# A change to a kernel

A Trainium2 kernel in raw Bass for eight cores. Each change is traced through the code before it is run; then its result is given, and at the end why.

## The inputs

From the reference program:

~~~python
kernel_name = 'mk_seq_postln_d1_jaxref_1024_518ee9'
def setup_inputs(seed: int = 0):
    np.random.seed(seed)
    _w = jnp.asarray
    def _L0_attn_setup():
        import jax, jax.numpy as jnp
        import numpy as np
        GAMMA = 0.9
        SCALE_BASE = 512.0
        def _xpos(x, downscale=False):
            B, L, D = x.shape
            half = D // 2
            scale_vec = (jnp.arange(0, D, 2, dtype=jnp.float32) + 0.4 * D) / (1.4 * D)
            power = jnp.arange(L, dtype=jnp.float32) / SCALE_BASE
            scale = scale_vec[None, :] ** power[:, None]
            if downscale:
                scale = 1.0 / scale
            inv_freq = 1.0 / 10000.0 ** (jnp.arange(half, dtype=jnp.float32) / half)
            sinusoid = jnp.arange(L, dtype=jnp.float32)[:, None] * inv_freq[None, :]
            sin = jnp.repeat(jnp.sin(sinusoid) * scale, 2, axis=-1)
            cos = jnp.repeat(jnp.cos(sinusoid) * scale, 2, axis=-1)
            x_even = x[..., 0::2]
            x_odd = x[..., 1::2]
            rot = jnp.stack((-x_odd, x_even), axis=-1).reshape(x.shape)
            return x * cos + rot * sin
        def _get_D(seq_len):
            n = jnp.arange(seq_len, dtype=jnp.float32)[:, None]
            m = jnp.arange(seq_len, dtype=jnp.float32)[None, :]
            D = GAMMA ** jnp.abs(n - m)
            return D
        key = jax.random.key(seed)
        k1, k2, k3, k4 = jax.random.split(key, 4)
        B, L, H, Dh = (8, 2048, 1024, 1024)
        X = jax.random.normal(k1, (B, L, H), dtype=jnp.float32)
        W_Q = jax.random.normal(k2, (H, Dh), dtype=jnp.float32) / H
        W_K = jax.random.normal(k3, (H, Dh), dtype=jnp.float32) / H
        W_V = jax.random.normal(k4, (H, Dh), dtype=jnp.float32) / H
        return {'X': X, 'W_Q': W_Q, 'W_K': W_K, 'W_V': W_V}
    _L0_attn_in = _L0_attn_setup()
    def _L0_ffn_setup():
        import jax, jax.numpy as jnp
        import numpy as np
        D_MODEL = 1024
        D_FF = 4096
        NUM_EXPERTS = 8
        TOP_K = 2
        BATCH = 4
        SEQ = 2048
        key = jax.random.key(seed)
        ks = jax.random.split(key, 8)
        s = 0.02
        x = jax.random.normal(ks[0], (BATCH, SEQ, D_MODEL), dtype=jnp.float32)
        router_w = jax.random.normal(ks[1], (D_MODEL, NUM_EXPERTS), dtype=jnp.float32) * s
        router_b = jnp.zeros((NUM_EXPERTS,), dtype=jnp.float32)
        W1 = jax.random.normal(ks[2], (NUM_EXPERTS, D_MODEL, D_FF), dtype=jnp.float32) * s
        b1 = jnp.zeros((NUM_EXPERTS, D_FF), dtype=jnp.float32)
        W2 = jax.random.normal(ks[3], (NUM_EXPERTS, D_FF, D_MODEL), dtype=jnp.float32) * s
        b2 = jnp.zeros((NUM_EXPERTS, D_MODEL), dtype=jnp.float32)
        return {'x': x, 'router_w': router_w, 'router_b': router_b, 'W1': W1, 'b1': b1, 'W2': W2, 'b2': b2}
    _L0_ffn_in = _L0_ffn_setup()
    _d = {
        "L0_attn_X": _L0_attn_in["X"],
        "L0_attn_W_Q": _L0_attn_in["W_Q"],
        "L0_attn_W_K": _L0_attn_in["W_K"],
        "L0_attn_W_V": _L0_attn_in["W_V"],
        "L0_ffn_router_w": _L0_ffn_in["router_w"],
        "L0_ffn_router_b": _L0_ffn_in["router_b"],
        "L0_ffn_W1": _L0_ffn_in["W1"],
        "L0_ffn_b1": _L0_ffn_in["b1"],
        "L0_ffn_W2": _L0_ffn_in["W2"],
        "L0_ffn_b2": _L0_ffn_in["b2"],
    }
    _x0 = _d["L0_attn_X"]
    _d["L0_attn_X"] = jax.random.normal(jax.random.fold_in(jax.random.key(seed), 1), (8, 4096, 1024), dtype=_x0.dtype)
    del _x0
    return _d
~~~

## The kernel

This version passes the check below. Parts that the changes do not touch are left out, as marked.

~~~python
import contextlib
import itertools
import numpy as np
import ml_dtypes
import concourse.bass as bass
import concourse.mybir as mybir
from concourse.bass_utils import run_bass_kernel_spmd
F32 = mybir.dt.float32
BF16 = mybir.dt.bfloat16
I32 = mybir.dt.int32
U32 = mybir.dt.uint32
AF = mybir.ActivationFunctionType
ALU = mybir.AluOpType
AX = mybir.AxisListType.X
L = 4096
D = 1024
DC = 8
TC = 32
NQ = 32
DFF = 4096
FC = 32
NE = 8
BAND = 384
GW = 2 * BAND + 128
TT = 256
NTILE = 2 * L // TT + NE - 1
SEG = L
NSLOT = NE * SEG + TT
FAR = 1048576.0
K_IOTA, K_THR, K_TILE, K_BASE, K_COL, K_TOK, K_ONE = 0, 8, 23, 62, 70, 72, 104
K_ALL = 112
GAMMA = 0.9
EPS = 1e-5
# ... lines 34 to 51 left out
    part = np.arange(128, dtype=np.float32)[:, None]
# ... lines 53 to 61 left out
def win_chunks(t):
    return max(0, t - BAND // 128), min(TC, t + 1 + BAND // 128)
class Steps:
    def __init__(self):
        self.n = 0
    def up(self):
        self.n += 1
        return self.n
def build():
    nc = bass.Bass("TRN2", target_bir_lowering=False)
    xt = nc.dram_tensor("xt", [D, L], F32, kind="ExternalInput").ap()
    xtok = nc.dram_tensor("xtok", [L, D], F32, kind="ExternalInput").ap()
    wq_d = nc.dram_tensor("wq", [128, DC * D], F32, kind="ExternalInput").ap()
    wk_d = nc.dram_tensor("wk", [4 * 128, 2048], F32, kind="ExternalInput").ap()
    wv_d = nc.dram_tensor("wv", [2 * 128, 4096], F32, kind="ExternalInput").ap()
    cq_d = nc.dram_tensor("cq", [512, L], F32, kind="ExternalInput").ap()
    sq_d = nc.dram_tensor("sq", [512, L], F32, kind="ExternalInput").ap()
    ck_d = nc.dram_tensor("ck", [512, L], F32, kind="ExternalInput").ap()
    sk_d = nc.dram_tensor("sk", [512, L], F32, kind="ExternalInput").ap()
    g_d = nc.dram_tensor("gband", [128, GW], F32, kind="ExternalInput").ap()
    sm_d = nc.dram_tensor("small", [128, 384], BF16, kind="ExternalInput").ap()
    k_d = nc.dram_tensor("consts", [128, K_ALL], F32, kind="ExternalInput").ap()
    empty_d = nc.dram_tensor("empty", [NSLOT, 4], I32, kind="ExternalInput").ap()
    rw_d = nc.dram_tensor("rw", [D, NE], F32, kind="ExternalInput").ap()
    rbb_d = nc.dram_tensor("rbb", [128, NE], F32, kind="ExternalInput").ap()
    wa_d = [nc.dram_tensor(f"wa{j}", [NE * 128, 2048], F32, kind="ExternalInput").ap() for j in range(4)]
    wf_d = [None] + [nc.dram_tensor(f"wf{j}", [NE * 128, 8192], F32, kind="ExternalInput").ap() for j in range(1, 8)]
    b1_d = nc.dram_tensor("b1", [NE * 128, FC], F32, kind="ExternalInput").ap()
    b2_d = nc.dram_tensor("b2", [NE, D], F32, kind="ExternalInput").ap()
    out_d = nc.dram_tensor("out", [L, D], F32, kind="ExternalOutput").ap()
    x2k_d = nc.dram_tensor("x2k_s", [L, D], BF16, kind="Internal").ap()
    slot_d = nc.dram_tensor("slot_s", [NSLOT, 4], I32, kind="Internal").ap()
    SB_BASE = 18432
    SB_LIMIT = 229376 - 256
    class Bump:
        def __init__(self, base):
            self.off = base
        def sb(self, name, shape, dtype):
            self.off = (self.off + 31) & ~31
            t = nc.alloc_sbuf_tensor_at(name, shape, dtype, offset=self.off)
            self.off += int(np.prod(shape[1:])) * (2 if dtype == BF16 else 4)
            assert self.off <= SB_LIMIT, (name, self.off)
            return t
    P = Bump(SB_BASE)
# ... lines 106 to 139 left out
    wix_s = P.sb("wix_s", [128, NTILE], I32)
# ... lines 141 to 146 left out
    A = Bump(persist_end)
# ... lines 148 to 150 left out
    Z = Bump(kv_end)
# ... lines 152 to 159 left out
    Z = Bump(kv_end)
# ... lines 161 to 171 left out
    rsc_s = Z.sb("rsc_s", [128, 1024], F32)
    pb_s = Z.sb("pb_s", [128, GW], BF16)
    pt_s = Z.sb("pt_s", [128, 7 * 128], BF16)
    g_s = Z.sb("g_s", [128, GW], F32)
    xr_s = [Z.sb(f"xr{i}", [128, D], F32) for i in range(2)]
    Z = Bump(persist_end)
    w2_s = [Z.sb(f"w2g{g}", [128, 8192], BF16) for g in range(4)]
    w1_s = [Z.sb(f"w1g{g}", [128, 8192], BF16) for g in range(4)]
    assert Z.off == kv_end
    xg_s = [Z.sb(f"xg{i}", [128, 2 * D], BF16) for i in range(3)]
    ag_s = Z.sb("ag_s", [128, 2 * D], F32)
    h_s = Z.sb("h_s", [128, FC * TT], BF16)
    xT_s = [Z.sb(f"xT{i}", [128, DC * TT], BF16) for i in range(2)]
    b2_s = Z.sb("b2_s", [128, D], F32)
    yv_s = Z.sb("yv_s", [128, 2 * D], F32)
    on_s = Z.sb("on_s", [128, 2 * D], F32)
    psA = nc.alloc_psum_tensor("psA", [128, 1024], F32)
    psA2 = nc.alloc_psum_tensor("psA2", [128, 1024], F32)
    psB = nc.alloc_psum_tensor("psB", [128, 1024], F32)
    psT = nc.alloc_psum_tensor("psT", [128, 1024], BF16)
    psC = nc.alloc_psum_tensor("psC", [128, 512], F32)
    stack = contextlib.ExitStack()
    sem = lambda name: stack.enter_context(nc.semaphore(name))
    with stack:
# ... lines 196 to 246 left out
        slix0_done = sem("slix0_done")
        zero_done = sem("zero_done")
        sl_ld = [sem(f"sl_ld{i}") for i in range(5)]
        xg_ld = [sem(f"xg_ld{i}") for i in range(3)]
        b1_ld = [sem(f"b1_ld{i}") for i in range(2)]
        b2_ld = sem("b2_ld")
        wa_ld = [sem(f"wa_ld{k}") for k in range(4)]
        w1_ld = [sem(f"w1_ld{g}") for g in range(4)]
        w2_ld = [sem(f"w2_ld{g}") for g in range(4)]
        ag_ld = sem("ag_ld")
        xT_ps = sem("xT_ps")
        xT_cp = sem("xT_cp")
        h_ps = sem("h_ps")
        h_done = sem("h_done")
        y_ps = sem("y_ps")
        w2_half = sem("w2_half")
        ab_done = sem("ab_done")
        yv_done = sem("yv_done")
# ... lines 265 to 269 left out
        def kv_order(tb):
            idx = range(4 * tb, 4 * tb + 4)
            if tb in (0, 7):
                return [("k", i) for i in idx] + [("v", i) for i in idx]
            return [(kind, i) for i in idx for kind in ("k", "v")]
        def sp_kv(e):
            for idx in range(32):
# ... lines 277 to 280 left out
                if idx == 0:
                    e.wait_ge(xsl_ld[0], 16)
                e.dma_start(out=cs_s[sl][:, 0:512], in_=ck_d[row, col]).then_inc(cs_ld[sl], 16)
                e.dma_start(out=cs_s[sl][:, 512:1024], in_=sk_d[row, col]).then_inc(cs_ld[sl], 16)
                if idx == 8:
                    e.dma_start(out=sm_s[:], in_=sm_d).then_inc(pre_ld, 16)
# ... lines 287 to 289 left out
        def sp_turns(e, t):
            sl = t % 2
            tok = slice(t * 128, (t + 1) * 128)
            if t >= 2:
                e.wait_ge(q_rot, 2 * (t - 1))
            e.dma_start(out=cqs_s[sl][:].rearrange("p (c n) -> p c n", n=128),
                        in_=cq_d.rearrange("(c p) n -> p c n", p=128)[:, :, tok]).then_inc(cqs_ld[sl], 16)
            e.dma_start(out=sqs_s[sl][:].rearrange("p (c n) -> p c n", n=128),
                        in_=sq_d.rearrange("(c p) n -> p c n", p=128)[:, :, tok]).then_inc(cqs_ld[sl], 16)
        def sp_rows(e, t):
            if t >= 2:
                e.wait_ge(v1_add, t - 1)
            e.dma_start(out=xr_s[t % 2][:], in_=xtok[t * 128:(t + 1) * 128, :]).then_inc(xr_ld[t % 2], 16)
# ... lines 303 to 323 left out
        def _(e):
            sp_kv(e)
            sp_attention(e)
            e.wait_ge(out_wr, 32 * NTILE)
        def pool_slab(e, tb):
            if tb >= 2:
                e.wait_ge(v_ps, 4 * (tb - 1))
                e.wait_ge(k_ps, 8 * (tb - 1))
            e.dma_start(out=xsl_s[tb % 2][:].rearrange("p (c n) -> p c n", n=512),
                        in_=xt.rearrange("(c p) n -> p c n", p=128)[:, :, tb * 512:(tb + 1) * 512]
                        ).then_inc(xsl_ld[tb % 2], 16)
        def pool_kv(e):
            pool_slab(e, 0)
            for i in range(4):
                e.dma_start(out=wk_s[i][:], in_=wk_d[i * 128:(i + 1) * 128, :]).then_inc(wk_ld[i], 16)
            for i in range(2):
                e.dma_start(out=wv_s[i][:], in_=wv_d[i * 128:(i + 1) * 128, :]).then_inc(wv_ld[i], 16)
            pool_slab(e, 1)
            e.dma_start(out=rwb_s[:].rearrange("p (c e) -> p c e", e=NE),
                        in_=rw_d.rearrange("(c p) e -> p c e", p=128)).then_inc(rw_ld, 16)
            for tb in range(2, 8):
                pool_slab(e, tb)
        bound = {}
        def pool_tile_load(e, t):
            if t >= 2:
                e.wait_ge(q_ps, t - 1)
            e.dma_start(out=xq_s[t % 2][:].rearrange("p (c n) -> p c n", n=128),
                        in_=xt.rearrange("(c p) n -> p c n", p=128)[:, :, t * 128:(t + 1) * 128]
                        ).then_inc(xq_ld[t % 2], 16)
        def pool_scatter(e, u):
            sl = u % 4
            e.wait_ge(si_done, u + 1)
            e.wait_ge(pay_done, u + 1)
            if u == 0:
                e.wait_ge(empty_wr, 16)
            for k in range(2):
                e.indirect_dma_start(slot_d, bass.IndirectOffsetOnAxis(si_s[sl][:, k:k + 1], 0),
                                     pay_s[sl][:, 4 * k:4 * k + 4], None).then_inc(slot_wr[sl], 16)
        def pool_attention(e):
# ... lines 363 to 368 left out
            for t in range(NQ + 3):
# ... lines 370 to 373 left out
                for g in range(3):
                    k = t - (8 * g + 12)
                    if 0 <= k < 4:
                        e.wait_ge(pv_ps, 8 * g + 11)
                        part = slice(k * 2048, (k + 1) * 2048)
                        if g == 0:
                            e.dma_start(out=w1_s[0][:, part], in_=wa_d[k][0:128, :]).then_inc(wa_ld[k], 16)
                        else:
                            e.dma_start(out=w1_s[g][:, part], in_=wf_d[g][0:128, part]).then_inc(w1_ld[g], 16)
                if t == NQ - 1:
                    e.wait_ge(q_ps, NQ)
                    for i in range(3):
                        z = e.memset(xg_s[i][:], 0.0)
                    z.then_inc(zero_done, 1)
                    e.wait_ge(s_ps, 4 * NQ)
                    for g in range(2):
                        e.dma_start(out=w2_s[g][:], in_=wf_d[4 + g][0:128, :]).then_inc(w2_ld[g], 16)
        def pool_slots(e, i):
            if i >= 5:
                e.wait_ge(out_wr, 32 * (i - 4))
            for h in range(2):
                at = slix0_s[:, h:h + 1] if i == 0 else slix_s[:, 2 * i + h:2 * i + h + 1]
                e.indirect_dma_start(sl_s[i % 5][:, 4 * h:4 * h + 4], None, slot_d,
                                     bass.IndirectOffsetOnAxis(at, 0)
                                     ).then_inc(sl_ld[i % 5], 16)
        def pool_tokens(e, i):
            e.wait_ge(sl_ld[i % 5], 32 * (i // 5 + 1))
            if i >= 3:
                e.wait_ge(xT_ps, 2 * (i - 2))
                e.wait_ge(ag_fill, 2 * (i - 2))
            for h in range(2):
                e.indirect_dma_start(xg_s[i % 3][:, h * D:(h + 1) * D], None, x2k_d,
                                     bass.IndirectOffsetOnAxis(sl_s[i % 5][:, 4 * h:4 * h + 1], 0),
                                     bounds_check=bound["token"], oob_is_err=False).then_inc(xg_ld[i % 3], 16)
        def pool_first_bias(e, i):
            if i >= 2:
                e.wait_ge(h_done, FC * (i - 1))
            e.indirect_dma_start(b1_s[i % 2][:], None, b1_d, bass.IndirectOffsetOnAxis(bix_s[:, i:i + 1], 0),
                                 bounds_check=bound["weight"], oob_is_err=False).then_inc(b1_ld[i % 2], 16)
        def pool_second_bias(e, i):
            if i >= 1:
                e.wait_ge(ab_done, 2 * i)
            e.indirect_dma_start(b2_s[:], None, b2_d, bass.IndirectOffsetOnAxis(eix_s[:, i:i + 1], 0),
                                 bounds_check=bound["expert"], oob_is_err=False).then_inc(b2_ld, 16)
        def pool_w1_quarter(e, i, k):
            e.wait_ge(h_ps, 16 * (i - 1) + k + 1)
            e.indirect_dma_start(w1_s[0][:, k * 2048:(k + 1) * 2048], None, wa_d[k],
                                 bass.IndirectOffsetOnAxis(wix_s[:, i:i + 1], 0),
                                 bounds_check=bound["weight"], oob_is_err=False).then_inc(wa_ld[k], 16)
        def pool_w1(e, i, g):
            e.wait_ge(h_ps, 16 * (i - 1) + 4 * g + 4)
            e.indirect_dma_start(w1_s[g][:], None, wf_d[g], bass.IndirectOffsetOnAxis(wix_s[:, i:i + 1], 0),
                                 bounds_check=bound["weight"], oob_is_err=False).then_inc(w1_ld[g], 16)
        def pool_w2(e, i, g):
            if g % 2 == 0:
                e.wait_ge(w2_half, 2 * (i - 1) + g // 2 + 1)
            else:
                e.wait_ge(y_ps, 4 * (i - 1) + g + 1)
            e.indirect_dma_start(w2_s[g][:], None, wf_d[4 + g], bass.IndirectOffsetOnAxis(wix_s[:, i:i + 1], 0),
                                 bounds_check=bound["weight"], oob_is_err=False).then_inc(w2_ld[g], 16)
        def pool_rows_out(e, i, h):
            e.wait_ge(out_done, 2 * i + h + 1)
            e.indirect_dma_start(out_d, bass.IndirectOffsetOnAxis(sl_s[i % 5][:, 4 * h:4 * h + 1], 0),
                                 on_s[:, h * D:(h + 1) * D], None,
                                 bounds_check=bound["token"], oob_is_err=False).then_inc(out_wr, 16)
        def pool_sums_in(e, i):
            if i >= 1:
                e.wait_ge(out_wr, 32 * i)
            for h in range(2):
                e.wait_ge(ag_fill, 2 * i + h + 1)
                e.indirect_dma_start(ag_s[:, h * D:(h + 1) * D], None, out_d,
                                     bass.IndirectOffsetOnAxis(sl_s[i % 5][:, 4 * h + 2:4 * h + 3], 0),
                                     bounds_check=bound["token"], oob_is_err=False).then_inc(ag_ld, 16)
        def pool_experts(e):
            e.wait_ge(slix0_done, 2)
# ... lines 449 to 452 left out
            e.wait_ge(zero_done, 1)
            bound["token"] = e.to_reg(L - 1)
            bound["weight"] = e.to_reg(NE * 128 - 1)
            bound["expert"] = e.to_reg(NE - 1)
            pool_slots(e, 0)
            pool_tokens(e, 0)
            e.wait_ge(slix_done, 2)
            pool_slots(e, 1)
            e.wait_ge(map_done, 3)
            pool_first_bias(e, 0)
            pool_tokens(e, 1)
            pool_slots(e, 2)
            e.wait_ge(pv_ps, NQ)
            e.dma_start(out=w1_s[3][:], in_=wf_d[3][0:128, :]).then_inc(w1_ld[3], 16)
            for g in range(2, 4):
                e.dma_start(out=w2_s[g][:], in_=wf_d[4 + g][0:128, :]).then_inc(w2_ld[g], 16)
            for i in range(NTILE):
                more = i + 1 < NTILE
                if i >= 1:
                    pool_w2(e, i, 3)
                if i + 2 < NTILE:
                    pool_tokens(e, i + 2)
                if more:
                    pool_first_bias(e, i + 1)
                    for k in range(4):
                        pool_w1_quarter(e, i + 1, k)
                if i >= 1:
                    pool_rows_out(e, i - 1, 0)
                    pool_rows_out(e, i - 1, 1)
                if more:
                    pool_w1(e, i + 1, 1)
                pool_second_bias(e, i)
                pool_sums_in(e, i)
                if more:
                    pool_w1(e, i + 1, 2)
                    pool_w1(e, i + 1, 3)
                if i + 3 < NTILE:
                    pool_slots(e, i + 3)
                if more:
                    for g in range(3):
                        pool_w2(e, i + 1, g)
            pool_rows_out(e, NTILE - 1, 0)
            pool_rows_out(e, NTILE - 1, 1)
        @block.gpsimd
        def _(e):
            pool_kv(e)
            pool_attention(e)
            pool_experts(e)
# ... lines 501 to 529 left out
        def pe_kv(e):
            for tb in range(8):
                e.wait_ge(xsl_ld[tb % 2], 16 * (tb // 2 + 1))
                for kind, idx in kv_order(tb):
                    if kind == "k":
                        pe_key(e, idx)
                    else:
                        pe_value(e, idx)
# ... lines 538 to 553 left out
        def pe_probs_transpose(e, t):
            lo, hi = win_chunks(t)
            e.wait_ge(pb_done, t + 1)
            if t == 0:
                e.wait_ge(pre_ld, 48)
            if t >= 2:
                e.wait_ge(x2t_cp, t - 1 if t < NQ - 1 else NQ - 1)
            for i in range(hi - lo):
                tr = e.transpose(psT[:, i * 128:(i + 1) * 128], pb_s[:, i * 128:(i + 1) * 128], id_s)
            tr.then_inc(pt_ps, 1)
        def pe_pv(e, t):
            lo, hi = win_chunks(t)
            e.wait_ge(q_free, min(t + 3, NQ))
            e.wait_ge(pt_cp, t + 1)
            for i in range(hi - lo):
                for nb in range(2):
                    mm = e.matmul(psB[:, nb * 512:(nb + 1) * 512], pt_s[:, i * 128:(i + 1) * 128],
                                  v_s[lo + i][:, nb * 512:(nb + 1) * 512],
                                  start=(i == 0), stop=(i == hi - lo - 1))
            mm.then_inc(pv_ps, 1)
# ... lines 574 to 590 left out
        def pe_x2_transpose(e, t):
            e.wait_ge(x2k_done, t + 1)
            e.wait_ge(pt_cp, min(t + 2, NQ) if t != NQ - 2 else NQ - 1)
            for c in range(DC):
                tr = e.transpose(psT[:, c * 128:(c + 1) * 128], x2k_t[t % 2][:, c * 128:(c + 1) * 128], id_s)
            tr.then_inc(x2_ps, 1)
        def pe_rank(e, u):
            e.wait_ge(oh_done, u + 1)
            e.wait_ge(lg_up, u + 1)
            if u >= 1:
                e.wait_ge(base_up, u)
            e.matmul(psC[:, 8:16], below_s, ohb_s[u % 4][:], start=True, stop=True)
            e.matmul(psC[:, 16:24], every_s, ohb_s[u % 4][:], start=True, stop=True).then_inc(rank_ps, 1)
        def pe_router(e, u):
            e.wait_ge(x2t_cp, u + 1)
            if u == 0:
                e.wait_ge(rw_ld, 16)
            if u >= 1:
                e.wait_ge(base_up, u)
            for di in range(DC):
                mm = e.matmul(psC[:, 0:NE], x2t_t[u % 2][:, di * 128:(di + 1) * 128],
                              rwb_s[:, di * NE:(di + 1) * NE], start=(di == 0), stop=(di == DC - 1))
            mm.then_inc(r_ps, 1)
# ... lines 614 to 641 left out
        def pe_tokens(e, i, h):
            e.wait_ge(xg_ld[i % 3], 32 * (i // 3 + 1))
            e.wait_ge(x2t_cp, NQ)
            if 2 * i + h >= 1:
                e.wait_ge(xT_cp, 2 * i + h)
            for c in range(DC):
                tr = e.transpose(psT[:, c * 128:(c + 1) * 128],
                                 xg_s[i % 3][:, h * D + c * 128:h * D + (c + 1) * 128], id_s)
            tr.then_inc(xT_ps, 1)
        def pe_first(e, i, g):
            if g >= 1:
                e.wait_ge(w1_ld[g], 16 * (i + 1) + (48 if g < 3 else 0))
            for k in range(4):
                if g == 0:
                    e.wait_ge(wa_ld[k], 16 * (i + 1))
                n = 16 * i + 4 * g + k
                ps = psA if n % 4 < 2 else psA2
                if n >= 4:
                    e.wait_ge(h_done, 2 * (n - 3))
                for b in range(2):
                    for di in range(DC):
                        mm = e.matmul(ps[:, (n % 2) * 512 + b * TT:(n % 2) * 512 + (b + 1) * TT],
                                      w1_s[g][:, k * 2048 + di * 256 + b * 128:k * 2048 + di * 256 + (b + 1) * 128],
                                      xT_s[i % 2][:, di * TT:(di + 1) * TT],
                                      start=(di == 0), stop=(di == DC - 1))
                mm.then_inc(h_ps, 1)
        def pe_second(e, i, nb, kh, h):
            c, g = 4 * i + 2 * nb + h, 2 * nb + kh
            if kh == 0 and c >= 2:
                e.wait_ge(yv_done, c - 1)
            if h == 0:
                e.wait_ge(w2_ld[g], 16 * (i + 1))
            for fc in range(16 * kh, 16 * kh + 16):
                if nb == 0 and h == 0:
                    e.wait_ge(h_done, FC * i + fc + 1)
                mm = e.matmul(psB[:, h * 512:(h + 1) * 512],
                              h_s[:, fc * TT + h * 128:fc * TT + (h + 1) * 128],
                              w2_s[g][:, (fc % 16) * 512:(fc % 16 + 1) * 512],
                              start=(fc == 0), stop=(fc == FC - 1))
            if kh == 1:
                mm.then_inc(y_ps, 1)
            elif h == 1:
                mm.then_inc(w2_half, 1)
        def pe_experts(e):
            e.wait_ge(exp_done, 4 * NQ)
# ... lines 687 to 700 left out
        def _(e):
            pe_kv(e)
            pe_attention(e)
            pe_experts(e)
        v = Steps()
        def dve_value(e, idx):
            ps = psA2 if idx % 2 == 0 else psB
            e.wait_ge(v_ps, idx + 1)
            e.tensor_copy(v_s[idx][:], ps[:]).then_inc(v_cp, 1)
        def dve_key(e, idx):
# ... lines 711 to 722 left out
            e.wait_ge(dve, v.up())
            e.tensor_sub(kt_s[pr][:, col], t1, t2).then_inc(k_rot, 1)
            e.wait_ge(k_rot, 2 * idx + 1)
            e.tensor_mul(t1, ko, Ct).then_inc(dve, 1)
            v.up()
            e.tensor_mul(t2, ke, St).then_inc(dve, 1)
            e.wait_ge(dve, v.up())
            e.tensor_add(kt_s[pr + 4][:, col], t1, t2).then_inc(k_rot, 1)
        def dve_kv(e):
            for tb in range(8):
                order = kv_order(tb)
                if tb in (0, 7):
                    order = [order[i] for i in (0, 1, 2, 4, 3, 5, 6, 7)]
                else:
                    order = [order[i ^ 1] for i in range(8)]
                for kind, idx in order:
                    if kind == "k":
                        dve_key(e, idx)
                    else:
                        dve_value(e, idx)
# ... lines 743 to 782 left out
        def dve_ln1(e, t):
            e.wait_ge(pv_ps, t + 1)
            e.wait_ge(xr_ld[t % 2], 16 * (t // 2 + 1))
            if t >= 1:
                e.wait_ge(x2k_done, t)
            e.tensor_add(v1_s[:], psB[:], xr_s[t % 2][:]).then_inc(v1_add, 1)
            e.wait_ge(v1_add, t + 1)
            dve_norm(e, v1_s[:], t, -0.5)
        def dve_max(e, t, q):
            ps = psA if q % 2 == 0 else psA2
            e.wait_ge(s_ps, 4 * t + q + 1)
            if t >= 1 and q == 0:
                e.wait_ge(eq_done, t)
            e.reduce_max(mq_s[:, q:q + 1], ps[:], axis=AX, negate=True).then_inc(m_done, 1)
        def dve_least(e, t):
            a, b, mn = s1_s[:, 0:1], s1_s[:, 1:2], s1_s[:, 2:3]
            e.wait_ge(m_done, 4 * t + 4)
            e.tensor_tensor(a, mq_s[:, 0:1], mq_s[:, 1:2], ALU.min).then_inc(dve, 1)
            v.up()
            e.tensor_tensor(b, mq_s[:, 2:3], mq_s[:, 3:4], ALU.min).then_inc(dve, 1)
            e.wait_ge(dve, v.up())
            e.tensor_tensor(mn, a, b, ALU.min).then_inc(dve, 1)
            e.wait_ge(dve, v.up())
            e.tensor_scalar(dq_s[:], mq_s[:], -1.0, mn, op0=ALU.mult, op1=ALU.add).then_inc(dq_done, 1)
        def dve_probs(e, t):
# ... lines 808 to 810 left out
            e.wait_ge(dve, v.up())
            e.reduce_sum(zz, t4, axis=AX).then_inc(dve, 1)
            e.wait_ge(dve, v.up())
            e.reciprocal(rz, zz).then_inc(dve, 1)
# ... lines 815 to 830 left out
        def dve_choose(e, u):
# ... lines 832 to 837 left out
            if u == 0:
                e.wait_ge(pre_ld, 48)
            e.tensor_add(lg_s[:], psC[:, 0:NE], rbb_s[:]).then_inc(lg_up, 1)
            e.wait_ge(lg_up, u + 1)
            e.max(mx_s[:], lg_s[:]).then_inc(dve, 1)
# ... lines 843 to 879 left out
        def dve_place(e, u):
# ... lines 881 to 893 left out
            e.wait_ge(dve, v.n)
            e.reduce_sum(rk_s[:], pr_s[:].rearrange("p (k x) -> p k x", x=8), axis=AX).then_inc(dve, 1)
            e.wait_ge(dve, v.up())
            if u >= 4:
                e.wait_ge(slot_wr[sl], 32 * (u // 4))
            e.tensor_copy(si_s[sl][:], rk_s[:]).then_inc(si_done, 1)
        def dve_map(e):
# ... lines 901 to 907 left out
            e.wait_ge(dve, v.up())
            e.reduce_sum(n_s[:], gt_s[:, 0:120].rearrange("p (x k) -> p x k", k=15), axis=AX).then_inc(dve, 1)
            e.wait_ge(dve, v.up())
            e.tensor_scalar(nt_s[:], n_s[:], 1.0, None, op0=ALU.add).then_inc(dve, 1)
# ... lines 912 to 918 left out
            e.wait_ge(dve, v.up())
            e.reduce_sum(ei_s[:], over, axis=AX).then_inc(dve, 1)
            e.wait_ge(dve, v.up())
            e.tensor_tensor(over, over, nt_s[:].unsqueeze(1).broadcast_to([128, NTILE, 8]), ALU.mult).then_inc(dve, 1)
            e.wait_ge(dve, v.up())
            e.reduce_sum(st_s[:], over, axis=AX).then_inc(dve, 1)
            e.wait_ge(dve, v.up())
            e.tensor_sub(st_s[:], tile, st_s[:]).then_inc(dve, 1)
# ... lines 927 to 930 left out
            e.wait_ge(dve, v.up())
            e.tensor_scalar(row_s[:], row_s[:], float(NE * SEG), None, op0=ALU.min).then_inc(dve, 1)
            v.up()
            e.tensor_scalar(ei_s[:], ei_s[:], float(NE - 1), None, op0=ALU.min).then_inc(dve, 1)
            e.wait_ge(dve, v.up())
            for h in range(2):
# ... lines 937 to 941 left out
            e.tensor_copy(bix_s[:], row_s[:]).then_inc(map_done, 1)
            e.tensor_copy(wix_s[:, 0:1], row_s[:, 0:1]).then_inc(dve, 1)
            v.up()
            e.tensor_copy(eix_s[:, 0:1], ei_s[:, 0:1]).then_inc(dve, 1)
# ... lines 946 to 950 left out
            e.tensor_add(eix_s[:, 1:NTILE], st_s[:, 1:NTILE], ei_s[:, 1:NTILE]).then_inc(map_done, 1)
            e.tensor_add(wix_s[:, 1:NTILE], st_s[:, 1:NTILE], row_s[:, 1:NTILE]).then_inc(map_done, 1)
        def dve_attention(e):
            e.wait_ge(pre_ld, 48)
# ... lines 955 to 984 left out
        def dve_tokens(e, i, h):
            e.wait_ge(xT_ps, 2 * i + h + 1)
            if i >= 2:
                e.wait_ge(h_ps, 16 * (i - 1))
            e.tensor_copy(xT_s[i % 2][:].rearrange("p (c n) -> p c n", n=TT)[:, :, h * 128:(h + 1) * 128],
                          psT[:].rearrange("p (c n) -> p c n", n=128)).then_inc(xT_cp, 1)
        def dve_fill(e, i):
            e.wait_ge(xg_ld[i % 3], 32 * (i // 3 + 1))
            if i == 0:
                e.wait_ge(zero_done, 1)
                e.wait_ge(pt_ps, NQ)
            else:
                e.wait_ge(sum_done, 2 * i)
            for h in range(2):
                e.tensor_copy(ag_s[:, h * D:(h + 1) * D], xg_s[i % 3][:, h * D:(h + 1) * D]).then_inc(ag_fill, 1)
        def dve_weigh(e, i, j):
            nb, h = j // 2, j % 2
            e.wait_ge(y_ps, 4 * i + j + 1)
            if j == 0 and i >= 1:
                e.wait_ge(out_done, 2 * i)
            gate = sl_s[i % 5][:, 4 * h + 1:4 * h + 2].bitcast(F32)
            cols = slice(h * D + nb * 512, h * D + (nb + 1) * 512)
            e.tensor_scalar(yv_s[:, cols], psB[:, h * 512:(h + 1) * 512], gate, None,
                            op0=ALU.mult).then_inc(yv_done, 1)
        def dve_sum(e, i, h):
            if h == 0:
                e.wait_ge(ag_ld, 32 * (i + 1))
                e.wait_ge(b2_ld, 16 * (i + 1))
            gate = sl_s[i % 5][:, 4 * h + 1:4 * h + 2].bitcast(F32)
            a, y = ag_s[:, h * D:(h + 1) * D], yv_s[:, h * D:(h + 1) * D]
            e.scalar_tensor_tensor(a, b2_s[:], gate, a, op0=ALU.mult, op1=ALU.add).then_inc(ab_done, 1)
            e.wait_ge(ab_done, 2 * i + h + 1)
            e.wait_ge(yv_done, 4 * i + h + 3)
            e.tensor_add(y, y, a).then_inc(sum_done, 1)
        def dve_tile_norm(e, i, h):
            e.wait_ge(sum_done, 2 * i + h + 1)
            dve_norm(e, yv_s[:, h * D:(h + 1) * D], NQ + 2 * i + h, sl_s[i % 5][:, 4 * h + 3:4 * h + 4].bitcast(F32))
# ... lines 1022 to 1038 left out
        def _(e):
            dve_kv(e)
            dve_attention(e)
            dve_experts(e)
        a_ = Steps()
        def act_kv(e):
            for idx in range(32):
                if idx >= 2:
                    e.wait_ge(k_rot, 2 * (idx - 1))
                for half in range(2):
                    e.wait_ge(k_ps, 2 * idx + half + 1)
                    cols = slice(half * 512, (half + 1) * 512)
                    e.copy(kf_s[idx % 2][:, cols], psA[:, cols]).then_inc(kf_cp, 1)
        def act_norm(e, vbuf, dst, done, i, half):
            e.wait_ge(vep_done, i + 1)
            e.activation(s1_s[:, 10:11], s1_s[:, 13:14], AF.Ln).then_inc(act, 1)
            e.wait_ge(act, a_.up())
            if i >= 1:
                e.wait_ge(nmr_done, i)
            e.activation(s1_s[:, 11:12], s1_s[:, 10:11], AF.Exp, scale=half).then_inc(rstd_done, 1)
            e.wait_ge(rstd_done, i + 1)
            e.wait_ge(nmr_done, i + 1)
            e.activation(dst, vbuf, AF.Identity, bias=s1_s[:, 12:13], scale=s1_s[:, 11:12]).then_inc(done, 1)
        def act_exp(e, t, q):
            ps = psA if q % 2 == 0 else psA2
            e.wait_ge(m_done, 4 * t + q + 1)
            if t >= 1 and q == 0:
                e.wait_ge(pb_done, t)
            e.activation(exp_s[:, q * 1024:(q + 1) * 1024], ps[:], AF.Exp, bias=mq_s[:, q:q + 1],
                         accum_out=zq_s[:, q:q + 1]).then_inc(exp_done, 1)
        def act_choose(e, u):
            e.wait_ge(nd_done, u + 1)
            e.activation(ga_s[:, 1:2], ga_s[:, 0:1], AF.Exp).then_inc(e2_done, 1)
        def act_rest(e, t):
            e.wait_ge(dq_done, t + 1)
            e.wait_ge(exp_done, 4 * t + 4)
            e.activation(eq_s[:], dq_s[:], AF.Exp).then_inc(eq_done, 1)
        def act_probs_copy(e, u):
            lo, hi = win_chunks(u)
            e.wait_ge(pt_ps, u + 1)
            if u >= 1:
                e.wait_ge(pv_ps, u)
            e.copy(pt_s[:, 0:(hi - lo) * 128], psT[:, 0:(hi - lo) * 128]).then_inc(pt_cp, 1)
        def act_x2t_copy(e, u):
            e.wait_ge(x2_ps, u + 1)
            if u >= 2:
                e.wait_ge(r_ps, u - 1)
            e.copy(x2t_t[u % 2][:], psT[:]).then_inc(x2t_cp, 1)
        def act_ln1(e, u):
            e.wait_ge(v1_add, u + 1)
            if u >= 2:
                e.wait_ge(x2k_wr[u % 2], 16 * (u // 2))
                e.wait_ge(x2_ps, u - 1)
            act_norm(e, v1_s[:], x2k_t[u % 2][:], x2k_done, u, -0.5)
# ... lines 1093 to 1117 left out
        def act_tile_norm(e, i, h):
            if h == 0 and i >= 1:
                e.wait_ge(out_wr, 32 * i)
            act_norm(e, yv_s[:, h * D:(h + 1) * D], on_s[:, h * D:(h + 1) * D], out_done, NQ + 2 * i + h,
                     sl_s[i % 5][:, 4 * h + 3:4 * h + 4].bitcast(F32))
        def act_experts(e):
            for i in range(NTILE):
                e.wait_ge(b1_ld[i % 2], 16 * (i // 2 + 1))
                if i >= 1:
                    e.wait_ge(y_ps, 4 * i)
                for fc in range(FC):
                    n, b = 16 * i + fc // 2, fc % 2
                    ps = psA if n % 4 < 2 else psA2
                    e.wait_ge(h_ps, n + 1)
                    e.activation(h_s[:, fc * TT:(fc + 1) * TT],
                                 ps[:, (n % 2) * 512 + b * TT:(n % 2) * 512 + (b + 1) * TT], AF.Relu,
# ... lines 1134 to 1139 left out
        def _(e):
            act_kv(e)
            act_attention(e)
            act_experts(e)
    return nc
def kernel(L0_attn_X, L0_attn_W_Q, L0_attn_W_K, L0_attn_W_V,
# ... lines 1146 to 1148 left out
    f32 = np.float32
    wq_p = np.ascontiguousarray(
        np.asarray(L0_attn_W_Q, f32)[:, perm].reshape(DC, 128, D).transpose(1, 0, 2)).reshape(128, DC * D)
    wk_p = np.ascontiguousarray(
        np.asarray(L0_attn_W_K, f32)[:, perm].reshape(DC, 128, 2, 4, 128).transpose(3, 1, 0, 2, 4)).reshape(512, 2048)
    wv = np.ascontiguousarray(
        np.asarray(L0_attn_W_V, f32).reshape(DC, 128, 2, 512).transpose(2, 1, 0, 3)).reshape(256, 4096)
    rbb = np.ascontiguousarray(np.broadcast_to(
        np.asarray(L0_ffn_router_b, f32)[None, :], (128, NE)))
    w1 = np.asarray(L0_ffn_W1, f32).reshape(NE, DC, 128, 4, 4, 256).transpose(3, 0, 2, 4, 1, 5).reshape(
        4, NE, 128, 4, 2048)
    w2 = np.asarray(L0_ffn_W2, f32).reshape(NE, 2, 16, 128, 2, 512).transpose(4, 1, 0, 3, 2, 5).reshape(
        4, NE, 128, 16, 512)
    wf = [np.ascontiguousarray(w[j]).reshape(NE * 128, 8192) for w in (w1, w2) for j in range(4)]
    wa = [np.ascontiguousarray(w1[0, :, :, j]).reshape(NE * 128, 2048) for j in range(4)]
    b1 = np.ascontiguousarray(
        np.asarray(L0_ffn_b1, f32).reshape(NE, FC, 128).transpose(0, 2, 1)).reshape(NE * 128, FC)
    b2 = np.ascontiguousarray(np.asarray(L0_ffn_b2, f32))
    rw = np.ascontiguousarray(np.asarray(L0_ffn_router_w, f32))
    X = np.asarray(L0_attn_X, f32)
    nc = build()
    in_maps = []
    for b in range(8):
        xb = np.ascontiguousarray(X[b])
        in_maps.append({
            "xt": np.ascontiguousarray(xb.T), "xtok": xb,
            "wq": wq_p, "wk": wk_p, "wv": wv,
            "cq": cq, "sq": sq, "ck": ck, "sk": sk, "gband": g,
            "small": small, "consts": consts, "empty": empty, "rw": rw, "rbb": rbb,
            "b1": b1, "b2": b2, **{f"wf{j}": wf[j] for j in range(1, 8)}, **{f"wa{j}": wa[j] for j in range(4)},
        })
    res = run_bass_kernel_spmd(nc, in_maps, core_ids=list(range(8)))
    return np.stack([res.results[b]["out"] for b in range(8)], axis=0)
~~~

## The check

Each version is built for the chip and then run in the instruction-level simulator with its race detector on. The run must end, and the outputs must be finite and agree with the reference within bounds. A version can fail by a data race, a semaphore race, a deadlock, NaN or inf, wrong values, a read of memory that it has not written, or a refusal by the build. The simulator fills memory that was never written with NaN and refuses most reads of bytes that still belong to an earlier tile.

## Change 1, to the kernel above

~~~diff
--- before.py
+++ after.py
@@ -84,8 +84,12 @@
     empty_d = nc.dram_tensor("empty", [NSLOT, 4], I32, kind="ExternalInput").ap()
     rw_d = nc.dram_tensor("rw", [D, NE], F32, kind="ExternalInput").ap()
     rbb_d = nc.dram_tensor("rbb", [128, NE], F32, kind="ExternalInput").ap()
-    wa_d = [nc.dram_tensor(f"wa{j}", [NE * 128, 2048], F32, kind="ExternalInput").ap() for j in range(4)]
-    wf_d = [None] + [nc.dram_tensor(f"wf{j}", [NE * 128, 8192], F32, kind="ExternalInput").ap() for j in range(1, 8)]
+    wa_d = [nc.dram_tensor(f"wa{j}", [NE * 128, 8192], F32, kind="ExternalInput").ap() for j in range(1)]
+    wb1_d = nc.dram_tensor("wb1", [NE * 128, 8192], F32, kind="ExternalInput").ap()
+    wcd_d = nc.dram_tensor("wcd", [NE * 128, 16384], F32, kind="ExternalInput").ap()
+    w2ab_d = nc.dram_tensor("w2ab", [NE * 128, 16384], F32, kind="ExternalInput").ap()
+    w2c_d = nc.dram_tensor("w2c", [NE * 128, 8192], F32, kind="ExternalInput").ap()
+    w2d_d = nc.dram_tensor("w2d", [NE * 128, 8192], F32, kind="ExternalInput").ap()
     b1_d = nc.dram_tensor("b1", [NE * 128, FC], F32, kind="ExternalInput").ap()
     b2_d = nc.dram_tensor("b2", [NE, D], F32, kind="ExternalInput").ap()
     out_d = nc.dram_tensor("out", [L, D], F32, kind="ExternalOutput").ap()
@@ -175,8 +179,11 @@
     g_s = Z.sb("g_s", [128, GW], F32)
     xr_s = [Z.sb(f"xr{i}", [128, D], F32) for i in range(2)]
     Z = Bump(persist_end)
-    w2_s = [Z.sb(f"w2g{g}", [128, 8192], BF16) for g in range(4)]
-    w1_s = [Z.sb(f"w1g{g}", [128, 8192], BF16) for g in range(4)]
+    w2ab_s = Z.sb("w2ab_s", [128, 16384], BF16)
+    w2_s = [w2ab_s[:, 0:8192], w2ab_s[:, 8192:16384]] + [Z.sb(f"w2g{g}", [128, 8192], BF16)[:] for g in (2, 3)]
+    w1_s = [Z.sb(f"w1g{g}", [128, 8192], BF16)[:] for g in (0, 1)]
+    w1cd_s = Z.sb("w1cd_s", [128, 16384], BF16)
+    w1_s += [w1cd_s[:, 0:8192], w1cd_s[:, 8192:16384]]
     assert Z.off == kv_end
     xg_s = [Z.sb(f"xg{i}", [128, 2 * D], BF16) for i in range(3)]
     ag_s = Z.sb("ag_s", [128, 2 * D], F32)
@@ -250,9 +257,13 @@
         xg_ld = [sem(f"xg_ld{i}") for i in range(3)]
         b1_ld = [sem(f"b1_ld{i}") for i in range(2)]
         b2_ld = sem("b2_ld")
-        wa_ld = [sem(f"wa_ld{k}") for k in range(4)]
-        w1_ld = [sem(f"w1_ld{g}") for g in range(4)]
-        w2_ld = [sem(f"w2_ld{g}") for g in range(4)]
+        wa_ld = [sem(f"wa_ld{k}") for k in range(1)]
+        wb1_ld = sem("wb1_ld")
+        wcd_ld = sem("wcd_ld")
+        w1d_ld = sem("w1d_ld")
+        w2ab_ld = sem("w2ab_ld")
+        w2c_ld = sem("w2c_ld")
+        w2d_ld = sem("w2d_ld")
         ag_ld = sem("ag_ld")
         xT_ps = sem("xT_ps")
         xT_cp = sem("xT_cp")
@@ -377,17 +388,19 @@
                         e.wait_ge(pv_ps, 8 * g + 11)
                         part = slice(k * 2048, (k + 1) * 2048)
                         if g == 0:
-                            e.dma_start(out=w1_s[0][:, part], in_=wa_d[k][0:128, :]).then_inc(wa_ld[k], 16)
+                            col = slice(k % 4 * 2048, (k % 4 + 1) * 2048)
+                            e.dma_start(out=w1_s[0][:, part], in_=wa_d[k // 4][0:128, col]).then_inc(wa_ld[k // 4], 16)
+                        elif g == 1:
+                            e.dma_start(out=w1_s[1][:, part], in_=wb1_d[0:128, part]).then_inc(wb1_ld, 16)
                         else:
-                            e.dma_start(out=w1_s[g][:, part], in_=wf_d[g][0:128, part]).then_inc(w1_ld[g], 16)
+                            e.dma_start(out=w1_s[2][:, part], in_=wcd_d[0:128, part]).then_inc(wcd_ld, 16)
                 if t == NQ - 1:
                     e.wait_ge(q_ps, NQ)
                     for i in range(3):
                         z = e.memset(xg_s[i][:], 0.0)
                     z.then_inc(zero_done, 1)
                     e.wait_ge(s_ps, 4 * NQ)
-                    for g in range(2):
-                        e.dma_start(out=w2_s[g][:], in_=wf_d[4 + g][0:128, :]).then_inc(w2_ld[g], 16)
+                    e.dma_start(out=w2ab_s[:], in_=w2ab_d[0:128, :]).then_inc(w2ab_ld, 16)
         def pool_slots(e, i):
             if i >= 5:
                 e.wait_ge(out_wr, 32 * (i - 4))
@@ -415,22 +428,31 @@
                 e.wait_ge(ab_done, 2 * i)
             e.indirect_dma_start(b2_s[:], None, b2_d, bass.IndirectOffsetOnAxis(eix_s[:, i:i + 1], 0),
                                  bounds_check=bound["expert"], oob_is_err=False).then_inc(b2_ld, 16)
-        def pool_w1_quarter(e, i, k):
-            e.wait_ge(h_ps, 16 * (i - 1) + k + 1)
-            e.indirect_dma_start(w1_s[0][:, k * 2048:(k + 1) * 2048], None, wa_d[k],
+        def pool_w1a(e, i, k):
+            e.wait_ge(h_ps, 16 * (i - 1) + 4 * (k + 1))
+            e.indirect_dma_start(w1_s[0][:, k * 8192:(k + 1) * 8192], None, wa_d[k],
                                  bass.IndirectOffsetOnAxis(wix_s[:, i:i + 1], 0),
                                  bounds_check=bound["weight"], oob_is_err=False).then_inc(wa_ld[k], 16)
-        def pool_w1(e, i, g):
-            e.wait_ge(h_ps, 16 * (i - 1) + 4 * g + 4)
-            e.indirect_dma_start(w1_s[g][:], None, wf_d[g], bass.IndirectOffsetOnAxis(wix_s[:, i:i + 1], 0),
-                                 bounds_check=bound["weight"], oob_is_err=False).then_inc(w1_ld[g], 16)
-        def pool_w2(e, i, g):
-            if g % 2 == 0:
-                e.wait_ge(w2_half, 2 * (i - 1) + g // 2 + 1)
-            else:
-                e.wait_ge(y_ps, 4 * (i - 1) + g + 1)
-            e.indirect_dma_start(w2_s[g][:], None, wf_d[4 + g], bass.IndirectOffsetOnAxis(wix_s[:, i:i + 1], 0),
-                                 bounds_check=bound["weight"], oob_is_err=False).then_inc(w2_ld[g], 16)
+        def pool_w1b(e, i):
+            e.wait_ge(h_ps, 16 * (i - 1) + 8)
+            e.indirect_dma_start(w1_s[1], None, wb1_d, bass.IndirectOffsetOnAxis(wix_s[:, i:i + 1], 0),
+                                 bounds_check=bound["weight"], oob_is_err=False).then_inc(wb1_ld, 16)
+        def pool_w1cd(e, i):
+            e.wait_ge(h_ps, 16 * (i - 1) + 16)
+            e.indirect_dma_start(w1cd_s[:], None, wcd_d, bass.IndirectOffsetOnAxis(wix_s[:, i:i + 1], 0),
+                                 bounds_check=bound["weight"], oob_is_err=False).then_inc(wcd_ld, 16)
+        def pool_w2ab(e, i):
+            e.wait_ge(y_ps, 4 * (i - 1) + 2)
+            e.indirect_dma_start(w2ab_s[:], None, w2ab_d, bass.IndirectOffsetOnAxis(wix_s[:, i:i + 1], 0),
+                                 bounds_check=bound["weight"], oob_is_err=False).then_inc(w2ab_ld, 16)
+        def pool_w2c(e, i):
+            e.wait_ge(w2_half, 2 * i)
+            e.indirect_dma_start(w2_s[2], None, w2c_d, bass.IndirectOffsetOnAxis(wix_s[:, i:i + 1], 0),
+                                 bounds_check=bound["weight"], oob_is_err=False).then_inc(w2c_ld, 16)
+        def pool_w2d(e, i):
+            e.wait_ge(y_ps, 4 * i)
+            e.indirect_dma_start(w2_s[3], None, w2d_d, bass.IndirectOffsetOnAxis(wix_s[:, i:i + 1], 0),
+                                 bounds_check=bound["weight"], oob_is_err=False).then_inc(w2d_ld, 16)
         def pool_rows_out(e, i, h):
             e.wait_ge(out_done, 2 * i + h + 1)
             e.indirect_dma_start(out_d, bass.IndirectOffsetOnAxis(sl_s[i % 5][:, 4 * h:4 * h + 1], 0),
@@ -463,34 +485,33 @@
             pool_tokens(e, 1)
             pool_slots(e, 2)
             e.wait_ge(pv_ps, NQ)
-            e.dma_start(out=w1_s[3][:], in_=wf_d[3][0:128, :]).then_inc(w1_ld[3], 16)
-            for g in range(2, 4):
-                e.dma_start(out=w2_s[g][:], in_=wf_d[4 + g][0:128, :]).then_inc(w2_ld[g], 16)
+            e.dma_start(out=w1_s[3][:], in_=wcd_d[0:128, 8192:16384]).then_inc(w1d_ld, 16)
+            e.dma_start(out=w2_s[2], in_=w2c_d[0:128, :]).then_inc(w2c_ld, 16)
+            e.dma_start(out=w2_s[3], in_=w2d_d[0:128, :]).then_inc(w2d_ld, 16)
             for i in range(NTILE):
                 more = i + 1 < NTILE
                 if i >= 1:
-                    pool_w2(e, i, 3)
+                    pool_w2d(e, i)
                 if i + 2 < NTILE:
                     pool_tokens(e, i + 2)
                 if more:
                     pool_first_bias(e, i + 1)
-                    for k in range(4):
-                        pool_w1_quarter(e, i + 1, k)
+                    for k in range(1):
+                        pool_w1a(e, i + 1, k)
                 if i >= 1:
                     pool_rows_out(e, i - 1, 0)
                     pool_rows_out(e, i - 1, 1)
                 if more:
-                    pool_w1(e, i + 1, 1)
+                    pool_w1b(e, i + 1)
                 pool_second_bias(e, i)
                 pool_sums_in(e, i)
                 if more:
-                    pool_w1(e, i + 1, 2)
-                    pool_w1(e, i + 1, 3)
+                    pool_w1cd(e, i + 1)
                 if i + 3 < NTILE:
                     pool_slots(e, i + 3)
                 if more:
-                    for g in range(3):
-                        pool_w2(e, i + 1, g)
+                    pool_w2ab(e, i + 1)
+                    pool_w2c(e, i + 1)
             pool_rows_out(e, NTILE - 1, 0)
             pool_rows_out(e, NTILE - 1, 1)
         @block.gpsimd
@@ -649,11 +670,15 @@
                                  xg_s[i % 3][:, h * D + c * 128:h * D + (c + 1) * 128], id_s)
             tr.then_inc(xT_ps, 1)
         def pe_first(e, i, g):
-            if g >= 1:
-                e.wait_ge(w1_ld[g], 16 * (i + 1) + (48 if g < 3 else 0))
+            if g == 1:
+                e.wait_ge(wb1_ld, 64 + 16 * i)
+            if g == 2:
+                e.wait_ge(wcd_ld, 64 + 16 * i)
+            if g == 3 and i == 0:
+                e.wait_ge(w1d_ld, 16)
             for k in range(4):
-                if g == 0:
-                    e.wait_ge(wa_ld[k], 16 * (i + 1))
+                if g == 0 and k % 4 == 0:
+                    e.wait_ge(wa_ld[k // 4], 64 + 16 * i)
                 n = 16 * i + 4 * g + k
                 ps = psA if n % 4 < 2 else psA2
                 if n >= 4:
@@ -669,8 +694,8 @@
             c, g = 4 * i + 2 * nb + h, 2 * nb + kh
             if kh == 0 and c >= 2:
                 e.wait_ge(yv_done, c - 1)
-            if h == 0:
-                e.wait_ge(w2_ld[g], 16 * (i + 1))
+            if h == 0 and g != 1:
+                e.wait_ge((w2ab_ld, None, w2c_ld, w2d_ld)[g], 16 * (i + 1))
             for fc in range(16 * kh, 16 * kh + 16):
                 if nb == 0 and h == 0:
                     e.wait_ge(h_done, FC * i + fc + 1)
@@ -1160,7 +1185,9 @@
     w2 = np.asarray(L0_ffn_W2, f32).reshape(NE, 2, 16, 128, 2, 512).transpose(4, 1, 0, 3, 2, 5).reshape(
         4, NE, 128, 16, 512)
     wf = [np.ascontiguousarray(w[j]).reshape(NE * 128, 8192) for w in (w1, w2) for j in range(4)]
-    wa = [np.ascontiguousarray(w1[0, :, :, j]).reshape(NE * 128, 2048) for j in range(4)]
+    pairs = lambda a, j: np.concatenate([a[j], a[j + 1]], axis=1)
+    wa = [np.ascontiguousarray(wf[0][:, j * 8192:(j + 1) * 8192]) for j in range(1)]
+    wcd, w2ab = pairs(wf, 2), pairs(wf, 4)
     b1 = np.ascontiguousarray(
         np.asarray(L0_ffn_b1, f32).reshape(NE, FC, 128).transpose(0, 2, 1)).reshape(NE * 128, FC)
     b2 = np.ascontiguousarray(np.asarray(L0_ffn_b2, f32))
@@ -1175,7 +1202,8 @@
             "wq": wq_p, "wk": wk_p, "wv": wv,
             "cq": cq, "sq": sq, "ck": ck, "sk": sk, "gband": g,
             "small": small, "consts": consts, "empty": empty, "rw": rw, "rbb": rbb,
-            "b1": b1, "b2": b2, **{f"wf{j}": wf[j] for j in range(1, 8)}, **{f"wa{j}": wa[j] for j in range(4)},
+            "b1": b1, "b2": b2, **{f"wa{j}": wa[j] for j in range(1)},
+            "wb1": wf[1], "wcd": wcd, "w2ab": w2ab, "w2c": wf[6], "w2d": wf[7],
         })
     res = run_bass_kernel_spmd(nc, in_maps, core_ids=list(range(8)))
     return np.stack([res.results[b]["out"] for b in range(8)], axis=0)
~~~

### Trace

1. The hunks in order.
 - DRAM inputs: `wa{j}` and `wf{j}` become `wa0`, `wb1`, `w2c`, `w2d` ([1024, 8192]) and `wcd`, `w2ab` ([1024, 16384]).
 - SBUF: `w2ab_s` and `w1cd_s` are double-width; `w1_s` and `w2_s` become lists of APs.
 - Semaphores: one `wa_ld`, then `wb1_ld`, `wcd_ld`, `w1d_ld`, `w2ab_ld`, `w2c_ld`, `w2d_ld`.
 - Attention prefetch: the same pieces with new sources and semaphores; the two `w2` loads become one.
 - Pool reloads: `pool_w1a`, `pool_w1b`, `pool_w1cd`, `pool_w2ab`, `pool_w2c`, `pool_w2d`.
 - `pool_experts`: the new calls.
 - `pe_first` and `pe_second`: new waits.
 - Host: concatenated weights and a new input map.

2. Addresses. The old order was `w2g0..3`, then `w1g0..3`, each 8192·2 = 16384 bytes per partition. The new order is `w2ab_s` (32768), `w2g2`, `w2g3`, `w1g0`, `w1g1`, `w1cd_s` (32768). All sizes are multiples of 32, so each group keeps its offset, and the total remains 131072, so `assert Z.off == kv_end` holds. The overlap with attention buffers is therefore unchanged. `w1_s += [...]` runs in `build` before any nested function reads the list.

3. Are AP list members usable where tensors stood? Uses are `w1_s[g][:, k * 2048 + ...]`, `w2_s[g][:, ...]`, `w1_s[3][:]` and bare `w2_s[2]`. Slicing an AP is already done on `wk_d` and `xtok`, which are `.ap()` results. Partitions remain dim 0 with one row step, and the columns lie inside 16384. The operands are legal.

4. Host content. `pairs(wf, 2)` puts `wf[2]` in columns 0:8192 and `wf[3]` in 8192:16384; both halves keep row = expert·128 + partition. `w1cd_s` has group 2 first and group 3 second, which agrees. `pairs(wf, 4)` is second-layer groups 0 and 1, matching `w2ab_s`. `w2c` is `wf[6]` and `w2d` is `wf[7]`, groups 2 and 3. `wa[0]` is `wf[0]` whole, and its quarter k sits at columns k·2048, as the old `w1[0, :, :, j]` did. Every new ExternalInput has an entry in the map.

5. First-layer prefetch counts. For g=0, k=0..3, `wa_d[k // 4]` is `wa_d[0]`, with `col` 0, 2048, 4096, 6144, and `wa_ld[0]` gets 4·16 = 64. For g=1, `wb1_ld` reaches 64; for g=2, `wcd_ld` reaches 64 from columns 0:8192 of `wcd`. Group 3 comes from `wcd_d[0:128, 8192:16384]` on its own `w1d_ld`, 16.

6. Can a shared semaphore be met by a mixture of increments? The Trainium skill's DMA page warns that two DMAs in flight on one semaphore make an intermediate value meaningless. `pe_first` for i=0 waits for `64 + 16 * 0`, the full sum of the four prefetches. Could tile 1's load contribute to that? `pool_w1a(e, 1, 0)` first waits `h_ps >= 16*0 + 4`, reached only after PE passed its 64 wait. `pool_w1b` waits 8 and `pool_w1cd` 16, each after the corresponding PE wait. So 64 comes from the prefetches alone, and 80 adds exactly one load. A middle trip, i=10, needs 224, with ten reloads issued; the last, i=38 (`NTILE` = 64 + 7 = 71 − 32 = 39 because 2·4096/256 is 32), needs 672 = 64 + 38·16. Consistent with `more`, which calls reloads for 1..38.

7. Reuse of `w1`. The matmuls of group 0, tile i end at n = 16i+3, so `h_ps` = 16i+4; `pool_w1a(e, i+1, 0)` waits 16i+4. Group 1 ends at 16i+8 and `pool_w1b` waits that. Groups 2 and 3 end at 16i+16, and `pool_w1cd` waits 16i+16 before overwriting both. The Trainium skill's TensorE page states that matmuls complete in program order, so the count covers the earlier reads.

8. Does group 3 miss a wait? At i=0 it waits `w1d_ld >= 16`. At i≥1 the code has no g=3 wait, but g=2 of the same tile waited for `wcd_ld` at 64 + 16i, whose latest increment belongs to the DMA that filled the whole `w1cd_s`. At i=0 the two halves have separate semaphores, both tested. The reload for tile 1 follows both via PE and `h_ps` 16, so the write-after-write on group 3 is ordered too.

9. Second-layer counts. `w2ab_ld`, `w2c_ld`, `w2d_ld` each get 16 from the prefetch and 16 per tile, so `16 * (i + 1)` is 16, 32, ..., 624 at i=38. The tuple index g picks 0, 2 or 3; `g != 1` keeps None out. Group 1 is (nb=0, kh=1); its accumulation starts in kh=0, whose h=0 call has already waited for the combined load. The order of calls lies in left-out lines of `pe_experts`, but `start=(fc == 0)` belongs to kh=0 and the printed body accumulates kh=1 onto it, so kh=0 precedes in any sequence that was right before.

10. Reuse of `w2`. `y_ps` rises once per (nb, h) at kh=1. `pool_w2ab(e, i+1)` waits 4i+2, the old wait of group 1: both h halves of nb=0 finished, so groups 0 and 1 are read out. `pool_w2c(e, i+1)` waits `w2_half` 2i+2, the old group-2 expression with i+1. `pool_w2d(e, i)` waits 4i, equal to the old 4(i−1)+4. No release became earlier, and group 0's became later.

11. Does a later release close a cycle? `pool_w1a` waits 16i+4 before anything else; the old fourth quarter waited the same value at that spot. Group 2 now waits 16i+16 rather than 16i+12, but the old group 3 followed with 16i+16 and nothing stood between them. To reach it, PE needs tile i's weights, issued in iteration i−1 or the prologue, and token/`h_done` progress independent of these calls. `pool_w2ab` waits 4i+2 where group 0 waited `w2_half` 2i+1 and group 1 then waited 4i+2, with only group 0 of tile i+1 between. PE does not need tile i+1's weights to finish nb=0 of tile i, so no cycle appears.

12. Are skipped gathers consistent? `wix_s` gains `st_s` for i≥1, apparently putting repeated experts out of bounds; the setup of that term is partly left out. Every new reload uses the same `wix_s[:, i:i + 1]` and `bound["weight"]` = 1023, and the combined tables also have 1024 rows, so both halves move or remain together. The offset axis 0 scales by the table's own row length, 16384.

13. Is a 16384-element row legal? It is 65536 bytes of fp32 source and 32768 bytes of bf16 destination. Casting is on the GpSimd queue, as the Trainium skill requires. That skill treats rows longer than 64 KiB as the case needing a cut; this row is exactly 64 KiB, and its count divides readily anyway. The limit of the indirect form is not given, so a small doubt remains.

14. Weighing: no count, address or ordering fault was found. The riskiest access is `pool_w1cd` overwriting both halves; `e.wait_ge(h_ps, 16 * (i - 1) + 16)` closes it, with `wcd_ld` at 64 + 16i guarding the readers. The forecast is a pass, with the 64 KiB row as the residual risk of refusal.

Verdict before the run: it passes the check (chance of passing: 88 in 100).

### Result

The version passed the check. It also gave the right result on a Trainium2 chip.

## Why change 1 passed

A near version failed with a data race:

~~~text
RaceCondition: Single-core race (core 0)
WRITE(w2g2_175) without proper synchronization with prior op READ(w2g2_175) which is PE instruction #6685, but this WRITE is only synchronized with PE instructions through #6684. The current op is SDMA packets on SWDGE queue 0 (qPoolDynamic) engines 0,1,2,3,4,5,6,7,8,9,10,11,12,13,14,15 (#151 on engine 0).
Prior Instruction I-9662 :  PE Matmult out=[dt.float32@psB_set:[[1024, 128], [1, 512]]] in=[dt.bfloat16@w2g2_175_set:[[8192, 128], [1, 512]], dt.bfloat16@h_s_184_set:[[8192, 128], [1, 128]]] start_tensor_calc=True stop_tensor_calc=False tile_size=(128, 128) tile_position=(0, 0) 
[cut]
~~~

From that version to this one:

~~~diff
--- before.py
+++ after.py
@@ -447,5 +447,5 @@
                                  bounds_check=bound["weight"], oob_is_err=False).then_inc(w2ab_ld, 16)
         def pool_w2c(e, i):
-            e.wait_ge(w2_half, i)
+            e.wait_ge(w2_half, 2 * i)
             e.indirect_dma_start(w2_s[2], None, w2c_d, bass.IndirectOffsetOnAxis(wix_s[:, i:i + 1], 0),
                                  bounds_check=bound["weight"], oob_is_err=False).then_inc(w2c_ld, 16)
~~~

The tightest place is the reload of `w2_s[2]`, second-layer group 2 (nb=1, kh=0). In `pe_second`, `w2_half` rises only at kh=0 with h=1, so it gains two per tile: the first for nb=0 (group 0), the second for nb=1 (group 2). After tile i-1 has finished reading group 2 the count is 2i. `e.wait_ge(w2_half, 2 * i)` in `pool_w2c(e, i)` waits for exactly that.

The near version waited for `i`. For tile 1 that is 1, reached when group 0 of tile 0 is done, before the group 2 matmuls. Nothing else on Pool makes up the difference: `pool_w2ab(e, 1)`, just before, waits `y_ps >= 2`, which ends nb=0 only. The message fits: an SDMA write on `qPoolDynamic` to `w2g2_175` is ordered only through PE instruction #6684, while #6685, a matmul reading `w2g2_175` into `psB` with `start_tensor_calc=True`, is the fc=16·0 opening of group 2. The trip is likely tile 1; the message does not name it.

The deciding rule comes from the code, the increments per tile on `w2_half`; the message confirms it. That a PE increment covers earlier matmuls rests on the Trainium skill's TensorE page: matmuls complete in program order.

The trace in hindsight. The forecast was right. Step 10 decided it: "`pool_w2c(e, i+1)` waits `w2_half` 2i+2", the count after both kh=0 halves of tile i. Recounted, the old expression for group 2 of tile i was 2(i-1)+2 = 2i, the same. It gave the equality without counting the increments, but the count bears it out.

One piece of step 6 is false: its chain for `NTILE`, "64 + 7 = 71 − 32 = 39", does not hold as written. `2 * L // TT` is 32 and `NE - 1` is 7, so `NTILE` is 32 + 7 = 39; the value and the last tile, i=38, are right, and nothing that follows depends on the slip. Recounted: 64 + 16·38 = 672 and 16·39 = 624.

The open doubt of step 13, the 64 KiB source row of `wcd` and `w2ab`, is settled: the build accepted it and the chip run gave the right result. Step 9 leaned on the order of calls in the left-out part of `pe_experts`, and step 12 on the partly left-out `dve_map`.

To carry over. When weight loads are merged and their reload waits rewritten, count how many times per tile the awaited semaphore rises and which rise follows the last read of that buffer; a threshold short by one increment can free the buffer before its last read, and here, with `w2_half` and group 2, even before its readers start.
